# Per-field bilinear transform followed by pairwise feature scores for each batch

A Trainium2 kernel in raw Bass, and a series of changes to it. Each change is traced through the code, then its result is given.

The kernel runs over 16 blocks of 128 batches, and splits the 200 fields into 100 pairs handled in 25 groups of four. For each group PE transposes a slice of `x` into PSUM, ACT copies it to `xt`, PE multiplies it by `w`, and ACT copies the bilinear result to `bl`. For each quad of four batches DVE gathers all fields from `xt` into a slot of `win`, PE multiplies the rows of `bl` by `win` into one of three score tiles, and ACT and DVE alternate in copying those tiles to `staging`. SP issues every load and store, while transposes and bilinear products of the next block are interleaved with the scores of the current one. Counting semaphores order each producer and consumer and give back the slots of the rings `x`, `win` and `staging`.

## The reference

~~~python
import numpy as np
import jax
import jax.numpy as jnp
def _softmax(x, axis=-1):
    return jax.nn.softmax(x, axis=axis)
def _gelu(x):
    return jax.nn.gelu(x, approximate=True)
def _silu(x):
    return jax.nn.silu(x)
def _sigmoid(x):
    return jax.nn.sigmoid(x)
def _layernorm(x, axis=-1, eps=1e-05):
    m = jnp.mean(x, axis=axis, keepdims=True)
    v = jnp.var(x, axis=axis, keepdims=True)
    return (x - m) / jnp.sqrt(v + eps)
def _scatter_add(tgt, idx, src, axis=0):
    return tgt.at[idx].add(src)
def _segment_sum(src, seg, n):
    return jax.ops.segment_sum(src, seg, n)
kernel_name = 'mk_rec_standalone_d1_rec_r8_f1486a'
def setup_inputs(seed: int=0):
    np.random.seed(seed)
    _w = jnp.asarray
    def _rec_inputs():
        import jax
        import jax.numpy as jnp
        _rk = jax.random.key(seed)
        r_feature = -0.0002422 + 0.999987 * jax.random.normal(jax.random.fold_in(_rk, 1), (2048, 200, 64), jnp.float32)
        return r_feature
    r_feature = _rec_inputs()
    def _L0_rec_setup():
        import jax, jax.numpy as jnp
        import numpy as np
        B, F, E = (256, 200, 64)
        key = jax.random.key(seed)
        k1, k2 = jax.random.split(key)
        feature = jax.random.normal(k1, (B, F, E), dtype=jnp.float32)
        weight = 0.01 * jax.random.normal(k2, (F, E, E), dtype=jnp.float32)
        return {'feature': feature, 'weight': weight}
    _L0_rec_all = _L0_rec_setup()
    _L0_rec_in = {k: v for k, v in _L0_rec_all.items() if k in ('weight',)}
    del _L0_rec_all
    return {'r_feature': r_feature, 'L0_rec_weight': _L0_rec_in['weight']}
def reference(r_feature, L0_rec_weight):
    import jax
    import jax.numpy as jnp
    def _L0_rec_ref(feature, weight):
        import jax, jax.numpy as jnp
        import numpy as np
        B, F, E = (256, 200, 64)
        bilinear = jnp.einsum('bie,ied->bid', feature, weight)
        out = jnp.einsum('bid,bjd->bij', bilinear, feature)
        return out
    y = _L0_rec_ref(r_feature, L0_rec_weight)
    return y
_drawn_inputs = setup_inputs
def setup_inputs(seed=0):
    import zlib
    import numpy as np
    out = dict(_drawn_inputs(seed))
    spreads = {}
    factors = {}
    for name, (base, spread) in spreads.items():
        noise = np.random.default_rng([zlib.crc32(name.encode()), seed]).standard_normal(out[name].shape)
        drawn = base * np.exp(spread * noise) if base else spread * noise
        out[name] = jnp.asarray(drawn.astype(out[name].dtype))
    for name, factor in factors.items():
        out[name] = (out[name] * factor).astype(out[name].dtype)
    return out
~~~

## The kernel

This version passes the check below.

~~~python
from contextlib import ExitStack
import concourse.bass as bass
from concourse import mybir
from concourse.alu_op_type import AluOpType as ALU
F32 = mybir.dt.float32
def feature_interaction(nc, feature, weight, out):
    B, F, E = feature.shape
    NB = 128
    BLOCKS = B // NB
    FH = F // 2
    C = 4
    R = 4
    NG = FH // C
    QUADS = NB // R
    PB = 2
    SETS_B = NB // PB
    XSLOTS = 3
    TILES = 3
    OSLOTS = 6
    WSLOTS = 3
    WG = 2
    FA = FH // 16 * 16
    assert 2 * E == 128 and B % NB == 0 and FH % C == 0 and NG <= QUADS and R == 2 * PB
    assert PB * F <= 512 and C * NB == 512 and OSLOTS % 2 == 0
    feature_v = feature.rearrange("b f e -> b (f e)")
    weight_v = weight.rearrange("(m h) e d -> h e m d", h=2)
    out_v = out.rearrange("b (m h) j -> m b (h j)", h=2)
    weighed_at = {t * 7 // 6: t for t in range(NG)}
    transposed_at = {k: t + 1 for k, t in weighed_at.items() if t + 1 < NG}
    transposed_at[QUADS - 1] = NG
    assert len(weighed_at) == NG and max(weighed_at) < QUADS - 2 and all(k >= t for k, t in weighed_at.items())
    ctx = ExitStack()
    with ctx:
        def sbuf(name, shape):
            return ctx.enter_context(nc.sbuf_tensor(name, shape, F32))
        def sem(name):
            return ctx.enter_context(nc.semaphore(name))
        w = sbuf("w", [128, FH, E])
        ident = sbuf("ident", [128, 128])
        x = sbuf("x", [128, XSLOTS, 2 * C * E])
        xt = sbuf("xt", [128, QUADS, QUADS, C, R])
        bl = sbuf("bl", [128, 2, NB, FH])
        win = sbuf("win", [128, WSLOTS, R, F + 1])
        staging = sbuf("staging", [FH, OSLOTS, PB, 2, F])
        ps = [ctx.enter_context(nc.psum_tensor(f"ps{q}", [128, 2, 512], F32)) for q in range(TILES)]
        tp = ctx.enter_context(nc.psum_tensor("tp", [128, 512], F32))
        bp = ctx.enter_context(nc.psum_tensor("bp", [128, 512], F32))
        tp_first = [tp[:], ps[0][:, 0, :], ps[0][:, 1, :]]
        bp_first = [bp[:], ps[1][:, 0, :], ps[1][:, 1, :]]
        w_loaded = [sem(f"w_loaded{i}") for i in range((NG + WG - 1) // WG)]
        x_loaded = [sem(f"x_loaded{i}") for i in range(XSLOTS)]
        ident_zero = sem("ident_zero")
        ident_ready = sem("ident_ready")
        transposed = sem("transposed")
        xt_stored = sem("xt_stored")
        bilinear_done = sem("bilinear_done")
        bl_stored = sem("bl_stored")
        own_filled = sem("own_filled")
        win_filled = sem("win_filled")
        scores_done = sem("scores_done")
        staged_act = sem("staged_act")
        staged_dve = sem("staged_dve")
        out_written = [sem(f"out_written{i}") for i in range(OSLOTS)]
        rest_written = [sem(f"rest_written{i}") for i in range(OSLOTS // 2)]
        block = ctx.enter_context(nc.Block())
        def transpose_tile(n, t):
            return tp_first[t % 3] if n == 0 else tp[:]
        def bilinear_tile(n, t):
            return bp_first[t % 3] if n == 0 else bp[:]
        def group_of_xt(n, t):
            return xt[:, t, :, :, :] if n % 2 == 0 else xt[:, :, t, :, :]
        def quad_of_xt(n, k):
            return xt[:, 0:NG, k, :, :] if n % 2 == 0 else xt[:, k, 0:NG, :, :]
        def group_of_bl(n, t):
            return bl[:, n % 2, :, C * t:C * (t + 1)]
        def rows_of_bl(n, b):
            return bl[:, n % 2, b, :]
        def wait_staged(engine, s):
            if s % 2 == 0:
                engine.wait_ge(staged_act, s // 2 + 1)
            else:
                engine.wait_ge(staged_dve, s // 2 + 1)
        @block.sync
        def _(sp):
            def load_x(at):
                n, t = at // NG, at % NG
                if at >= XSLOTS:
                    sp.wait_ge(transposed, at - XSLOTS + 1)
                sp.dma_start(x[:, at % XSLOTS, :],
                             feature_v[n * NB:(n + 1) * NB, 2 * C * E * t:2 * C * E * (t + 1)]
                             ).then_inc(x_loaded[at % XSLOTS], 16)
            def load_w(i):
                ms = slice(WG * C * i, min(WG * C * (i + 1), FH))
                for h in range(2):
                    sp.dma_start(w[64 * h:64 * h + 64, ms, :], weight_v[h, :, ms, :]).then_inc(w_loaded[i], 16)
            def store(s):
                slot = s % OSLOTS
                wait_staged(sp, s)
                sp.dma_start(out_v[0:FA, PB * s:PB * (s + 1), :], staging[0:FA, slot]
                             ).then_inc(out_written[slot], 16)
                if s % 2:
                    wait_staged(sp, s - 1)
                    sp.dma_start(out_v[FA:FH, PB * (s - 1):PB * (s + 1), :],
                                 staging[FA:FH, slot - 1:slot + 1].rearrange("p s b h j -> p (s b) (h j)")
                                 ).then_inc(rest_written[slot // 2], 16)
            for t in range(NG + XSLOTS):
                if t % WG == 0 and t < NG:
                    load_w(t // WG)
                load_x(t)
            for n in range(BLOCKS):
                for k in range(QUADS):
                    store(n * SETS_B + 2 * k)
                    store(n * SETS_B + 2 * k + 1)
                    if k in transposed_at:
                        at = (n + 1) * NG + transposed_at[k] + XSLOTS - 1
                        if at < BLOCKS * NG:
                            load_x(at)
            for slot in range(OSLOTS):
                uses = (BLOCKS * SETS_B - slot + OSLOTS - 1) // OSLOTS
                sp.wait_ge(out_written[slot], 16 * uses)
                if slot % 2:
                    sp.wait_ge(rest_written[slot // 2], 16 * uses)
        @block.gpsimd
        def _(pool):
            nc.gpsimd.memset(ident[:], 0.0).then_inc(ident_zero, 1)
            pool.wait_ge(ident_zero, 1)
            nc.gpsimd.affine_select(out=ident[:], in_=ident[:], compare_op=ALU.not_equal, fill=1.0,
                                    base=0, pattern=[[-1, 128]], channel_multiplier=1
                                    ).then_inc(ident_ready, 1)
        @block.tensor
        def _(pe):
            def transposes(at):
                n, t = at // NG, at % NG
                pe.wait_ge(x_loaded[at % XSLOTS], 16 * (at // XSLOTS + 1))
                if n:
                    pe.wait_ge(xt_stored, at)
                elif t >= 3:
                    pe.wait_ge(xt_stored, t - 2)
                for c in range(C):
                    last = nc.tensor.transpose(transpose_tile(n, t)[:, NB * c:NB * (c + 1)],
                                               x[:, at % XSLOTS, 2 * E * c:2 * E * (c + 1)], ident[:])
                last.then_inc(transposed, 1)
            def bilinear(n, t):
                at = n * NG + t
                pe.wait_ge(xt_stored, at + 1)
                if n == 0:
                    pe.wait_ge(w_loaded[t // WG], 32)
                    if t >= 3:
                        pe.wait_ge(bl_stored, t - 2)
                else:
                    pe.wait_ge(bl_stored, at)
                features = group_of_xt(n, t)
                for c in range(C):
                    for h in range(2):
                        last = nc.tensor.matmul(bilinear_tile(n, t)[64 * h:64 * h + 64, NB * c:NB * (c + 1)],
                                                w[64 * h:64 * h + 64, C * t + c, :],
                                                features[64 * h:64 * h + 64, :, c, :],
                                                start=True, stop=True)
                last.then_inc(bilinear_done, 1)
            def scores(n, k, i):
                s = n * SETS_B + 2 * k + i
                if k == 0 and i == 0:
                    pe.wait_ge(bl_stored, (n + 1) * NG)
                if i == 0:
                    pe.wait_ge(win_filled, n * QUADS + k + 1)
                if s >= TILES:
                    wait_staged(pe, s - TILES)
                for b in range(PB):
                    for h in range(2):
                        last = nc.tensor.matmul(ps[s % TILES][0:FH, h, F * b:F * (b + 1)],
                                                rows_of_bl(n, R * k + PB * i + b)[64 * h:64 * h + 64],
                                                win[64 * h:64 * h + 64, (n * QUADS + k) % WSLOTS, PB * i + b,
                                                    1 - h:1 - h + F],
                                                start=True, stop=True)
                last.then_inc(scores_done, 1)
            pe.wait_ge(ident_ready, 1)
            transposes(0)
            transposes(1)
            for t in range(NG):
                if t + 2 < NG:
                    transposes(t + 2)
                bilinear(0, t)
            transposes(NG)
            for n in range(BLOCKS):
                for k in range(QUADS):
                    scores(n, k, 0)
                    if k in transposed_at and (n + 1) * NG + transposed_at[k] < BLOCKS * NG:
                        transposes((n + 1) * NG + transposed_at[k])
                    scores(n, k, 1)
                    if k in weighed_at and n + 1 < BLOCKS:
                        bilinear(n + 1, weighed_at[k])
        def stage(engine, copy, staged, s):
            slot = s % OSLOTS
            engine.wait_ge(scores_done, s + 1)
            used = s // OSLOTS
            if used:
                engine.wait_ge(out_written[slot], 16 * used)
                engine.wait_ge(rest_written[slot // 2], 16 * used)
            copy(staging[:, slot, :, :, :].rearrange("p b h j -> p h b j"),
                 ps[s % TILES][0:FH, :, 0:PB * F].rearrange("p h (b j) -> p h b j", j=F)
                 ).then_inc(staged, 1)
        @block.scalar
        def _(act):
            def store_xt(at):
                n, t = at // NG, at % NG
                act.wait_ge(transposed, at + 1)
                if n:
                    act.wait_ge(bilinear_done, n * NG)
                    act.wait_ge(own_filled, (n - 1) * QUADS + t + 1)
                nc.scalar.copy(group_of_xt(n, t),
                               transpose_tile(n, t).rearrange("p (c k r) -> p k c r", c=C, r=R)
                               ).then_inc(xt_stored, 1)
            def store_bl(n, t):
                act.wait_ge(bilinear_done, n * NG + t + 1)
                if n >= 2:
                    act.wait_ge(scores_done, (n - 1) * SETS_B)
                nc.scalar.copy(group_of_bl(n, t), bilinear_tile(n, t).rearrange("p (c b) -> p b c", c=C)
                               ).then_inc(bl_stored, 1)
            store_xt(0)
            store_xt(1)
            for t in range(NG):
                if t + 2 < NG:
                    store_xt(t + 2)
                store_bl(0, t)
            store_xt(NG)
            for n in range(BLOCKS):
                for k in range(QUADS):
                    stage(act, nc.scalar.copy, staged_act, n * SETS_B + 2 * k)
                    if k in transposed_at and (n + 1) * NG + transposed_at[k] < BLOCKS * NG:
                        store_xt((n + 1) * NG + transposed_at[k])
                    if k in weighed_at and n + 1 < BLOCKS:
                        store_bl(n + 1, weighed_at[k])
        @block.vector
        def _(dve):
            def fill_own(q):
                n, k = q // QUADS, q % QUADS
                if k == 0:
                    dve.wait_ge(xt_stored, (n + 1) * NG)
                if q >= WSLOTS:
                    dve.wait_ge(scores_done, 2 * (q - WSLOTS) + 2)
                nc.vector.tensor_copy(win[:, q % WSLOTS, :, 1:F + 1:2].rearrange("p r (g c) -> p r g c", c=C),
                                      quad_of_xt(n, k).rearrange("p g c r -> p r g c")
                                      ).then_inc(own_filled, 1)
            def fill_other(q):
                dve.wait_ge(own_filled, q + 1)
                slot = q % WSLOTS
                nc.vector.tensor_copy(win[64:128, slot, :, 0:F:2], win[0:64, slot, :, 1:F + 1:2])
                nc.vector.tensor_copy(win[0:64, slot, :, 2:F + 1:2], win[64:128, slot, :, 1:F + 1:2]
                                      ).then_inc(win_filled, 1)
            LAST = BLOCKS * QUADS
            for q in range(WSLOTS - 1):
                fill_own(q)
                if q:
                    fill_other(q - 1)
            for q in range(LAST):
                if q + WSLOTS - 1 < LAST:
                    fill_own(q + WSLOTS - 1)
                if q + WSLOTS - 2 < LAST:
                    fill_other(q + WSLOTS - 2)
                stage(dve, nc.vector.tensor_copy, staged_dve, 2 * q + 1)
def kernel(r_feature, L0_rec_weight):
    import numpy as np
    import concourse.bacc as bacc
    from concourse.bass_utils import run_bass_kernel_spmd
    nc = bacc.Bacc("TRN2", target_bir_lowering=False, num_devices=1, dynamic_dma_scratch_size=128)
    feature = np.ascontiguousarray(r_feature)
    weight = np.ascontiguousarray(L0_rec_weight)
    B, F, _ = feature.shape
    feature_dram = nc.dram_tensor("feature_dram", feature.shape, F32, kind="ExternalInput").ap()
    weight_dram = nc.dram_tensor("weight_dram", weight.shape, F32, kind="ExternalInput").ap()
    out_dram = nc.dram_tensor("out_dram", (B, F, F), F32, kind="ExternalOutput").ap()
    feature_interaction(nc, feature_dram, weight_dram, out_dram)
    done = run_bass_kernel_spmd(nc, [{"feature_dram": feature, "weight_dram": weight}], core_ids=[0])
    return done.results[0]["out_dram"]
~~~

## The check

Each version is built for the chip and then run in the instruction-level simulator with its race detector on. The run must end, and the outputs must be finite and agree with the reference within bounds. A version can fail by a data race (a PSUM bank conflict among them), a semaphore race, a deadlock, NaN or inf, wrong values, a read of memory that it has not written, or a refusal by the build. The simulator fills memory that was never written with NaN and refuses most reads of bytes that still belong to an earlier tile.

## Change 1, to the kernel above

~~~diff
--- before.py
+++ after.py
@@ -14,10 +14,10 @@
     QUADS = NB // R
     PB = 2
     SETS_B = NB // PB
-    XSLOTS = 3
+    XSLOTS = 6
     TILES = 3
-    OSLOTS = 6
-    WSLOTS = 3
+    OSLOTS = 12
+    WSLOTS = 4
     WG = 2
     FA = FH // 16 * 16
     assert 2 * E == 128 and B % NB == 0 and FH % C == 0 and NG <= QUADS and R == 2 * PB
~~~

The change deepens three rings, raising XSLOTS from 3 to 6, OSLOTS from 6 to 12 and WSLOTS from 3 to 4. Two things are to be checked: whether the enlarged `x`, `staging` and `win` fit in each SBUF partition beside `w`, `xt` and `bl`, and whether the prefetch distance in `load_x` still matches the `transposed` counts that free the slots of `x`.

`w`, `ident`, `x`, `xt`, `bl`, `win` and `staging` are entered one after another on a single `ExitStack`, so all are live together. Per partition `w` takes 25,600 bytes, `ident` 512, `xt` 65,536 and `bl` 102,400. With `XSLOTS = 6` `x` takes 12,288, and with `WSLOTS = 4` `win` takes 12,864. That is 219,200 bytes ahead of `staging`. The Trainium skill's page "SBUF — State Buffer" gives a partition 224 KiB, or 229,376 bytes, so 10,176 remain even before the DMA scratch is taken. `staging` asks for 12 slots of 2 * 2 * 200 fp32, which is 38,400 bytes, and it does not fit.

The prefetch distance scales with the ring. The opening loop loads indices 0 to 30, the first later call gives 25 + 1 + 5 = 31, and `load_x` awaits `at - XSLOTS + 1` transposes, which covers the previous user of the slot. That arithmetic holds, but `staging` is allocated while the kernel is built, before any queue runs.

Verdict: the build refuses it.

Result: the version was refused by the build.

~~~text
AssertionError: ran out of SBUF while allocating tensor staging (dt.float32[100, 12, 2, 2, 200]); need 38400B, have 9888B (base=219456, top=229344)
  line 272, in kernel: feature_interaction(nc, feature_dram, weight_dram, out_dram)
  line 44, in feature_interaction: staging = sbuf("staging", [FH, OSLOTS, PB, 2, F])
  line 35, in sbuf: return ctx.enter_context(nc.sbuf_tensor(name, shape, F32))
~~~

## Change 2, to the kernel above

~~~diff
--- before.py
+++ after.py
@@ -14,9 +14,10 @@
     QUADS = NB // R
     PB = 2
     SETS_B = NB // PB
-    XSLOTS = 3
+    XSLOTS = 5
     TILES = 3
-    OSLOTS = 6
+    OSLOTS = 16
+    REST = 8
     WSLOTS = 3
     WG = 2
     FA = FH // 16 * 16
@@ -118,8 +119,8 @@
             for slot in range(OSLOTS):
                 uses = (BLOCKS * SETS_B - slot + OSLOTS - 1) // OSLOTS
                 sp.wait_ge(out_written[slot], 16 * uses)
-                if slot % 2:
-                    sp.wait_ge(rest_written[slot // 2], 16 * uses)
+                if slot % REST == REST - 1:
+                    sp.wait_ge(rest_written[slot // REST], 16 * (FH - FA) * uses)
         @block.gpsimd
         def _(pool):
             nc.gpsimd.memset(ident[:], 0.0).then_inc(ident_zero, 1)
@@ -184,9 +185,9 @@
             for n in range(BLOCKS):
                 for k in range(QUADS):
                     scores(n, k, 0)
+                    scores(n, k, 1)
                     if k in transposed_at and (n + 1) * NG + transposed_at[k] < BLOCKS * NG:
                         transposes((n + 1) * NG + transposed_at[k])
-                    scores(n, k, 1)
                     if k in weighed_at and n + 1 < BLOCKS:
                         bilinear(n + 1, weighed_at[k])
         def stage(engine, copy, staged, s):
~~~

The change deepens `x` and `staging`, adds REST, regroups the final `rest_written` waits, and moves `transposes` after the second `scores` call. Two things are to be checked: whether the increments that `store` makes on `rest_written` reach the counts the final loop awaits, and whether the enlarged `x` and `staging` fit in SBUF beside the unchanged `bl`.

In `store` the guard is still `if s % 2`, and each odd set adds 16 to `rest_written[slot // 2]`. With 1,024 sets and 16 slots every odd slot comes up 64 times, so `rest_written[0]` and `rest_written[1]` each end at 1,024. The final loop stops at slots 7 and 15, where `uses` is 64, and awaits 16 * 4 * 64 = 4,096 on those same two semaphores. SP could never pass that wait, which is a fault of the running kernel.

Another fault is met sooner, because SBUF is allocated while the kernel is built. Per partition `w` takes 25,600 bytes, `ident` 512, `x` 5 * 2,048 = 10,240, `xt` 65,536, `bl` with its two halves 102,400 and `win` 9,648, together 213,936. A partition has 229,376 bytes, so 15,440 remain before the DMA scratch. `staging`, the last `sbuf` call, asks for 16 slots of 3,200 bytes, or 51,200. It cannot be placed, and the build stops before any semaphore counts.

Verdict: the build refuses it.

Result: the version was refused by the build.

~~~text
AssertionError: ran out of SBUF while allocating tensor staging (dt.float32[100, 16, 2, 2, 200]); need 51200B, have 15152B (base=214192, top=229344)
  line 273, in kernel: feature_interaction(nc, feature_dram, weight_dram, out_dram)
  line 45, in feature_interaction: staging = sbuf("staging", [FH, OSLOTS, PB, 2, F])
  line 36, in sbuf: return ctx.enter_context(nc.sbuf_tensor(name, shape, F32))
~~~

## Change 3, to the kernel above

~~~diff
--- before.py
+++ after.py
@@ -14,14 +14,14 @@
     QUADS = NB // R
     PB = 2
     SETS_B = NB // PB
-    XSLOTS = 3
+    XSLOTS = 6
     TILES = 3
-    OSLOTS = 6
-    WSLOTS = 3
+    OSLOTS = 12
+    WSLOTS = 4
     WG = 2
     FA = FH // 16 * 16
     assert 2 * E == 128 and B % NB == 0 and FH % C == 0 and NG <= QUADS and R == 2 * PB
-    assert PB * F <= 512 and C * NB == 512 and OSLOTS % 2 == 0
+    assert PB * F <= 512 and C * NB == 512 and OSLOTS % 2 == 0 and (BLOCKS * QUADS) % WSLOTS == 0
     feature_v = feature.rearrange("b f e -> b (f e)")
     weight_v = weight.rearrange("(m h) e d -> h e m d", h=2)
     out_v = out.rearrange("b (m h) j -> m b (h j)", h=2)
@@ -39,7 +39,7 @@
         ident = sbuf("ident", [128, 128])
         x = sbuf("x", [128, XSLOTS, 2 * C * E])
         xt = sbuf("xt", [128, QUADS, QUADS, C, R])
-        bl = sbuf("bl", [128, 2, NB, FH])
+        bl = sbuf("bl", [128, NB, NB])
         win = sbuf("win", [128, WSLOTS, R, F + 1])
         staging = sbuf("staging", [FH, OSLOTS, PB, 2, F])
         ps = [ctx.enter_context(nc.psum_tensor(f"ps{q}", [128, 2, 512], F32)) for q in range(TILES)]
@@ -72,9 +72,11 @@
         def quad_of_xt(n, k):
             return xt[:, 0:NG, k, :, :] if n % 2 == 0 else xt[:, k, 0:NG, :, :]
         def group_of_bl(n, t):
-            return bl[:, n % 2, :, C * t:C * (t + 1)]
+            if n % 2 == 0:
+                return bl[:, C * t:C * (t + 1), :]
+            return bl[:, :, C * t:C * (t + 1)].rearrange("p b c -> p c b")
         def rows_of_bl(n, b):
-            return bl[:, n % 2, b, :]
+            return bl[:, 0:FH, b] if n % 2 == 0 else bl[:, b, 0:FH]
         def wait_staged(engine, s):
             if s % 2 == 0:
                 engine.wait_ge(staged_act, s // 2 + 1)
@@ -212,9 +214,9 @@
                                ).then_inc(xt_stored, 1)
             def store_bl(n, t):
                 act.wait_ge(bilinear_done, n * NG + t + 1)
-                if n >= 2:
-                    act.wait_ge(scores_done, (n - 1) * SETS_B)
-                nc.scalar.copy(group_of_bl(n, t), bilinear_tile(n, t).rearrange("p (c b) -> p b c", c=C)
+                if n:
+                    act.wait_ge(scores_done, (n - 1) * SETS_B + 2 * t + 2)
+                nc.scalar.copy(group_of_bl(n, t), bilinear_tile(n, t).rearrange("p (c b) -> p c b", c=C)
                                ).then_inc(bl_stored, 1)
             store_xt(0)
             store_xt(1)
@@ -262,7 +264,7 @@
     import numpy as np
     import concourse.bacc as bacc
     from concourse.bass_utils import run_bass_kernel_spmd
-    nc = bacc.Bacc("TRN2", target_bir_lowering=False, num_devices=1, dynamic_dma_scratch_size=128)
+    nc = bacc.Bacc("TRN2", target_bir_lowering=False, num_devices=1, dynamic_dma_scratch_size=256)
     feature = np.ascontiguousarray(r_feature)
     weight = np.ascontiguousarray(L0_rec_weight)
     B, F, _ = feature.shape
~~~

The change replaces the two halves of `bl` with one buffer whose layout alternates by block, and deepens the `x`, `staging` and `win` rings. Two things are to be checked: whether `group_of_bl`, the copy in `store_bl` and `rows_of_bl` agree on the cell order for both parities, and whether the `scores_done` wait protects cells that the previous block still reads.

In `store_bl` the source view is `"p (c b) -> p c b"`, 4 by 128 per partition, for both parities. The even destination `bl[:, C * t:C * (t + 1), :]` is 4 by 128 in that order, and the odd one, rearranged to `p c b`, also walks c outside and b inside. Field pair m = 4t + c of batch b lands at [m, b] in even blocks and at [b, m] in odd ones. `rows_of_bl` takes `bl[:, 0:FH, b]` and `bl[:, b, 0:FH]`, which are those cells.

Group t of block n overwrites indices 4t to 4t + 3 of the axis that held the batch in block n - 1. The reads at stake are those of quad t, sets 2t and 2t + 1, and `scores_done` at `(n - 1) * SETS_B + 2 * t + 2` counts both. Since `k >= t`, PE issues them ahead of `bilinear(n, t)`, so the wait is met. The deeper rings bring the tensors to 220,736 of 229,376 bytes, and 512 quads divide by 4.

Verdict: it passes the check.

Result: the version passed the check.

## Change 4, to the kernel above

~~~diff
--- before.py
+++ after.py
@@ -39,7 +39,7 @@
         ident = sbuf("ident", [128, 128])
         x = sbuf("x", [128, XSLOTS, 2 * C * E])
         xt = sbuf("xt", [128, QUADS, QUADS, C, R])
-        bl = sbuf("bl", [128, 2, NB, FH])
+        bl = sbuf("bl", [128, NB, NB])
         win = sbuf("win", [128, WSLOTS, R, F + 1])
         staging = sbuf("staging", [FH, OSLOTS, PB, 2, F])
         ps = [ctx.enter_context(nc.psum_tensor(f"ps{q}", [128, 2, 512], F32)) for q in range(TILES)]
@@ -72,9 +72,11 @@
         def quad_of_xt(n, k):
             return xt[:, 0:NG, k, :, :] if n % 2 == 0 else xt[:, k, 0:NG, :, :]
         def group_of_bl(n, t):
-            return bl[:, n % 2, :, C * t:C * (t + 1)]
+            if n % 2 == 0:
+                return bl[:, C * t:C * (t + 1), :]
+            return bl[:, :, C * t:C * (t + 1)].rearrange("p b c -> p c b")
         def rows_of_bl(n, b):
-            return bl[:, n % 2, b, :]
+            return bl[:, 0:FH, b] if n % 2 == 0 else bl[:, b, 0:FH]
         def wait_staged(engine, s):
             if s % 2 == 0:
                 engine.wait_ge(staged_act, s // 2 + 1)
@@ -262,7 +264,7 @@
     import numpy as np
     import concourse.bacc as bacc
     from concourse.bass_utils import run_bass_kernel_spmd
-    nc = bacc.Bacc("TRN2", target_bir_lowering=False, num_devices=1, dynamic_dma_scratch_size=128)
+    nc = bacc.Bacc("TRN2", target_bir_lowering=False, num_devices=1, dynamic_dma_scratch_size=256)
     feature = np.ascontiguousarray(r_feature)
     weight = np.ascontiguousarray(L0_rec_weight)
     B, F, _ = feature.shape
~~~

The change makes `bl` a single buffer whose layout alternates by block, leaves `store_bl` as it was, and raises the DMA scratch size. Two things are to be checked: whether the destination from `group_of_bl` has the same shape and element order as the source view in `store_bl`, and whether the waits in `store_bl` keep it from overwriting cells that `scores` has yet to read.

For both parities `group_of_bl` gives a destination of 4 by 128 per partition, c outside and b inside. The source in `store_bl` is `"p (c b) -> p b c"`, 128 by 4, b outside. Both hold 512 elements, and an operand is a start address with its own step and count pairs, so element j goes to element j. The `bilinear` matmul likewise streams a 32 by 4 `features` view into 128 columns. Destination (c, b) is position 128c + b and receives source pair b % 4 of batch 32c + b // 4. The cell for pair 4t of batch 1 thus gets pair 4t + 1 of batch 0.

Block n - 1 reads the cells of group t in quad t. `bilinear(n, t)` is issued behind those scores because `k >= t`, and the Trainium skill's page "TensorE: Matmul & The Clock Gate" has matmuls complete in program order. The `bilinear_done` wait therefore covers those reads, block 1 included. The cells are written in time with finite but permuted values, so `scores` multiplies the wrong batches and fields.

Verdict: it gives wrong values.

Result: the version gave wrong values.

~~~text
output 0 (2048, 200, 200): relative error 1.411e+00 (under 2e-2 is asked for); farthest at (2032, 16, 117): 3.890059232711792 for -1.8524123430252075
~~~
